# Raw Bass transformer block: VectorE filler write in the last attention tile, and the schedule of the saved first residual

A Trainium2 kernel in raw Bass, reviewed for correctness before it was run.

## The reference

~~~python
import numpy as np
import jax
import jax.numpy as jnp
def _softmax(x, axis=-1):
    return jax.nn.softmax(x, axis=axis)
def _gelu(x):
    return jax.nn.gelu(x, approximate=True)
def _silu(x):
    return jax.nn.silu(x)
def _sigmoid(x):
    return jax.nn.sigmoid(x)
def _layernorm(x, axis=-1, eps=1e-05):
    m = jnp.mean(x, axis=axis, keepdims=True)
    v = jnp.var(x, axis=axis, keepdims=True)
    return (x - m) / jnp.sqrt(v + eps)
def _scatter_add(tgt, idx, src, axis=0):
    return tgt.at[idx].add(src)
def _segment_sum(src, seg, n):
    return jax.ops.segment_sum(src, seg, n)
kernel_name = 'mk_sandwich_d1_jaxref_r8_681cf9'
def setup_inputs(seed: int=0):
    np.random.seed(seed)
    _w = jnp.asarray
    def _L0_attn_setup():
        import jax, jax.numpy as jnp
        import numpy as np
        H = 16
        NB = 64
        NH = 6
        key = jax.random.key(seed)
        k = jax.random.split(key, 6)
        E = 128
        B, S = (2, 256)
        return {'x': jax.random.normal(k[0], (B, S, E), jnp.float32), 'Wq': jax.random.normal(k[1], (E, E), jnp.float32) * E ** (-0.5), 'bq': jax.random.normal(k[2], (E,), jnp.float32) * 0.02, 'Wv': jax.random.normal(k[3], (E, E), jnp.float32) * E ** (-0.5), 'bv': jax.random.normal(k[4], (E,), jnp.float32) * 0.02, 'hyperplanes': jax.random.normal(k[5], (E // H + 1, NH), jnp.float32)}
    _L0_attn_in = _L0_attn_setup()
    def _L0_ffn_setup():
        import jax, jax.numpy as jnp
        import numpy as np
        D_IN, D_HID = (128, 512)
        def _ternary(key, shape):
            return jax.random.randint(key, shape, -1, 2).astype(jnp.float32)
        def _tlin(x, w, s):
            return jnp.einsum('bsi,oi->bso', x, w) * s
        key = jax.random.key(seed)
        ks = jax.random.split(key, 12)
        inv = lambda fan: 1.0 / np.sqrt(fan).astype(np.float32)
        return {'x': jax.random.normal(ks[0], (4, 256, D_IN), dtype=jnp.float32), 'w1_w': _ternary(ks[1], (D_HID, D_IN)), 'w1_s': jax.random.uniform(ks[2], (D_HID,), dtype=jnp.float32) * inv(D_IN), 'w2_w': _ternary(ks[3], (D_HID, D_IN)), 'w2_s': jax.random.uniform(ks[4], (D_HID,), dtype=jnp.float32) * inv(D_IN), 'h1_w': _ternary(ks[5], (D_HID, D_HID)), 'h1_s': jax.random.uniform(ks[6], (D_HID,), dtype=jnp.float32) * inv(D_HID), 'h2_w': _ternary(ks[7], (D_HID, D_HID)), 'h2_s': jax.random.uniform(ks[8], (D_HID,), dtype=jnp.float32) * inv(D_HID), 'w3_w': _ternary(ks[9], (D_IN, D_HID)), 'w3_s': jax.random.uniform(ks[10], (D_IN,), dtype=jnp.float32) * inv(D_HID)}
    _L0_ffn_in = _L0_ffn_setup()
    _d = {'L0_attn_x': _L0_attn_in['x'], 'L0_attn_Wq': _L0_attn_in['Wq'], 'L0_attn_bq': _L0_attn_in['bq'], 'L0_attn_Wv': _L0_attn_in['Wv'], 'L0_attn_bv': _L0_attn_in['bv'], 'L0_attn_hyperplanes': _L0_attn_in['hyperplanes'], 'L0_ffn_w1_w': _L0_ffn_in['w1_w'], 'L0_ffn_w1_s': _L0_ffn_in['w1_s'], 'L0_ffn_w2_w': _L0_ffn_in['w2_w'], 'L0_ffn_w2_s': _L0_ffn_in['w2_s'], 'L0_ffn_h1_w': _L0_ffn_in['h1_w'], 'L0_ffn_h1_s': _L0_ffn_in['h1_s'], 'L0_ffn_h2_w': _L0_ffn_in['h2_w'], 'L0_ffn_h2_s': _L0_ffn_in['h2_s'], 'L0_ffn_w3_w': _L0_ffn_in['w3_w'], 'L0_ffn_w3_s': _L0_ffn_in['w3_s']}
    _x0 = _d['L0_attn_x']
    _d['L0_attn_x'] = jax.random.normal(jax.random.fold_in(jax.random.key(seed), 1), (16, 512, 128), dtype=_x0.dtype)
    del _x0
    return _d
def reference(L0_attn_x, L0_attn_Wq, L0_attn_bq, L0_attn_Wv, L0_attn_bv, L0_attn_hyperplanes, L0_ffn_w1_w, L0_ffn_w1_s, L0_ffn_w2_w, L0_ffn_w2_s, L0_ffn_h1_w, L0_ffn_h1_s, L0_ffn_h2_w, L0_ffn_h2_s, L0_ffn_w3_w, L0_ffn_w3_s):
    def _L0_attn_ref(x, Wq, bq, Wv, bv, hyperplanes):
        import jax, jax.numpy as jnp
        import numpy as np
        H = 16
        NB = 64
        NH = 6
        B, S, E = x.shape
        Dh = E // H
        q = (x @ Wq.T + bq).reshape(B, S, H, Dh)
        v = (x @ Wv.T + bv).reshape(B, S, H, Dh)
        qa = jnp.concatenate([q, jnp.ones((B, S, H, 1), q.dtype)], axis=-1)
        proj = jnp.einsum('bshe,en->bshn', qa, hyperplanes)
        bits = (proj >= 0).astype(jnp.int32)
        buckets = jnp.einsum('bshn,n->bsh', bits, 2 ** jnp.arange(NH, dtype=jnp.int32))
        b_hs = buckets.transpose(0, 2, 1)
        q = q.transpose(0, 2, 1, 3)
        v = v.transpose(0, 2, 1, 3)
        scores = jnp.einsum('bhsd,bhtd->bhst', q, q) / jnp.sqrt(jnp.float32(E))
        same = (b_hs[:, :, :, None] == b_hs[:, :, None, :]).astype(scores.dtype)
        coeff = NB - 2 + same
        attn = jax.nn.softmax(scores * coeff, axis=-1)
        out = jnp.einsum('bhst,bhtd->bhsd', attn, v)
        return out.transpose(0, 2, 1, 3).reshape(B, S, E)
    def _L0_ffn_ref(x, w1_w, w1_s, w2_w, w2_s, h1_w, h1_s, h2_w, h2_s, w3_w, w3_s):
        import jax, jax.numpy as jnp
        import numpy as np
        D_IN, D_HID = (128, 512)
        def _ternary(key, shape):
            return jax.random.randint(key, shape, -1, 2).astype(jnp.float32)
        def _tlin(x, w, s):
            return jnp.einsum('bsi,oi->bso', x, w) * s
        h = jax.nn.silu(_tlin(x, w1_w, w1_s)) * _tlin(x, w2_w, w2_s)
        h = jax.nn.gelu(_tlin(h, h1_w, h1_s), approximate=False)
        h = jax.nn.gelu(_tlin(h, h2_w, h2_s), approximate=False)
        return _tlin(h, w3_w, w3_s)
    x = L0_attn_x
    x = x + _layernorm(_L0_attn_ref(_layernorm(x, axis=-1), L0_attn_Wq, L0_attn_bq, L0_attn_Wv, L0_attn_bv, L0_attn_hyperplanes), axis=-1)
    x = x + _layernorm(_L0_ffn_ref(_layernorm(x, axis=-1), L0_ffn_w1_w, L0_ffn_w1_s, L0_ffn_w2_w, L0_ffn_w2_s, L0_ffn_h1_w, L0_ffn_h1_s, L0_ffn_h2_w, L0_ffn_h2_s, L0_ffn_w3_w, L0_ffn_w3_s), axis=-1)
    return x
_drawn_inputs = setup_inputs
def setup_inputs(seed=0):
    import zlib
    import numpy as np
    out = dict(_drawn_inputs(seed))
    spreads = {}
    factors = {'L0_attn_bv': 3.199}
    for name, (base, spread) in spreads.items():
        noise = np.random.default_rng([zlib.crc32(name.encode()), seed]).standard_normal(out[name].shape)
        drawn = base * np.exp(spread * noise) if base else spread * noise
        out[name] = jnp.asarray(drawn.astype(out[name].dtype))
    for name, factor in factors.items():
        out[name] = (out[name] * factor).astype(out[name].dtype)
    return out
~~~

## The kernel before

This version failed with a data race:

~~~text
RaceCondition: Single-core race (core 0)
WRITE(rden) without proper synchronization with prior op WRITE(rden) which is DVE instruction #238, but this WRITE is only synchronized with DVE instructions through #235.
Prior Instruction I-2757 : DVE Reciprocal wait:S[o_psum]>=3 out=[dt.float32@rden_set:[[16, 128], [1, 16]]] in=[dt.float32@aux_bank_set+8:[[512, 128], [32, 16]]]  update:S[rden_done]++1
Current Instruction I-2760 : DVE Memset wait:S[coeff_done]>=64 out=[dt.float32@rden_set:[[16, 128], [1, 1]]] mode=Const constant=1065353216 
~~~

~~~python
from contextlib import ExitStack
import concourse.bass as bass
from concourse import mybir
FP32 = mybir.dt.float32
BF16 = mybir.dt.bfloat16
ALU = mybir.AluOpType
ACT = mybir.ActivationFunctionType
AXIS_X = mybir.AxisListType.X
P = 128
E = 128
H = 16
DH = E // H
NH = 6
BUCKETS = 2 ** NH
SEQ = 512
BATCH = 16
HID = 512
ST = SEQ // P
HT = HID // P
QUADS = H // 4
TILES = H * ST
QT = 4 * ST
PARTS = 3
KROWS = PARTS * PARTS * DH
VW = 32
EPS = 1e-5
MAX_LAG = 5
SUB_LAG = 7
EXP_LAG = 9
RING = 16
def sandwich_kernel(nc, x, wqT, bq, wvT, bv, hyper_blocks, hyper_bias, w1T, w2T, h1T, h2T, scales, w3T, w3_s, out):
    ctx = ExitStack()
    with ctx:
        def sb(name, shape, dt=FP32):
            return ctx.enter_context(nc.sbuf_tensor(name, shape, dt))
        def bank(name):
            return ctx.enter_context(nc.psum_tensor(name, [P, SEQ], FP32))
        def sem(name):
            return ctx.enter_context(nc.semaphore(name))
        q_scratch = nc.dram_tensor("q_scratch", [BATCH, PARTS * DH, H * SEQ], BF16, kind="Internal").ap()
        bucket_scratch = nc.dram_tensor("bucket_scratch", [BATCH, H * SEQ], BF16, kind="Internal").ap()
        wq_sb = sb("wq_sb", [P, E])
        wv_sb = sb("wv_sb", [P, E])
        bq_sb = sb("bq_sb", [P, 1])
        bv_sb = sb("bv_sb", [P, E])
        hyper_sb = sb("hyper_sb", [P, NH * H])
        hbias_sb = sb("hbias_sb", [P, NH, H])
        pow2_sb = sb("pow2_sb", [P, NH, H])
        w1_sb = sb("w1_sb", [P, HID])
        w2_sb = sb("w2_sb", [P, HID])
        h1_sb = sb("h1_sb", [P, HT, HID])
        h2_sb = sb("h2_sb", [P, HT, HID])
        w3_sb = sb("w3_sb", [P, HT, E])
        scales_sb = sb("scales_sb", [P, 4, HT])
        w3s_sb = sb("w3s_sb", [P, E])
        ident = sb("ident", [P, P])
        minus_half = sb("minus_half", [P, ST])
        x_in = sb("x_in", [P, ST, E])
        x_stats = sb("x_stats", [P, ST, 6])
        x_mv = sb("x_mv", [P, ST, 2])
        x_var = sb("x_var", [P, ST])
        x_rstd = sb("x_rstd", [P, ST])
        xnT = sb("xnT", [P, SEQ])
        qT = sb("qT", [P, SEQ])
        q_rest = xnT
        q_parts = sb("q_parts", [P, PARTS, SEQ], BF16)
        v_next = sb("v_next", [P, ST, H, DH])
        proj = sb("proj", [P, ST, NH, H])
        bcol_next = sb("bcol_next", [P, ST, H])
        brow16 = sb("brow16", [H, SEQ], BF16)
        stat_stack = sb("stat_stack", [P, 2, 4, SEQ], BF16)
        mov_stack = sb("mov_stack", [P, 2, 4, SEQ], BF16)
        brow = sb("brow", [P, 2, 4, SEQ], BF16)
        bcol = sb("bcol", [P, ST, H])
        coeff = sb("coeff", [P, 3, SEQ], BF16)
        logits = sb("logits", [P, RING, SEQ])
        rowmax = sb("rowmax", [P, TILES])
        max_row = sb("max_row", [P, 2, SEQ])
        probs = sb("probs", [P, 2, 4, ST, SEQ])
        v_pad = sb("v_pad", [P, ST, H, VW])
        oT = sb("oT", [P, SEQ])
        rden = sb("rden", [P, ST, 4])
        att = sb("att", [P, ST, E])
        x_res = sb("x_res", [P, ST, E])
        att_stats = sb("att_stats", [P, ST, 6])
        att_mv = sb("att_mv", [P, ST, 2])
        att_var = sb("att_var", [P, ST])
        att_rstd = sb("att_rstd", [P, ST])
        y1 = sb("y1", [P, ST, E])
        y1_kept = sb("y1_kept", [P, ST, E])
        end_stats = sb("end_stats", [P, ST, 6])
        end_mv = sb("end_mv", [P, ST, 2])
        end_var = sb("end_var", [P, ST])
        end_rstd = sb("end_rstd", [P, ST])
        ynT = sb("ynT", [P, SEQ])
        hid_a = sb("hid_a", [P, HT, SEQ])
        hid_b = sb("hid_b", [P, HT, SEQ])
        ffn = sb("ffn", [P, ST, E])
        s_bank = [bank(f"s_bank{n}") for n in range(3)]
        max_bank = bank("max_bank")
        f_bank = [bank(f"f_bank{n}") for n in range(2)]
        pv_bank = bank("pv_bank")
        aux_bank = bank("aux_bank")
        weights_in = sem("weights_in")
        stacks_clear = sem("stacks_clear")
        consts_made = sem("consts_made")
        x_loaded = sem("x_loaded")
        x_stats_done = sem("x_stats_done")
        x_mv_done = sem("x_mv_done")
        x_var_done = sem("x_var_done")
        x_rstd_done = sem("x_rstd_done")
        xn_done = sem("xn_done")
        xnT_psum = sem("xnT_psum")
        xnT_done = sem("xnT_done")
        q_psum = sem("q_psum")
        q_done = sem("q_done")
        v_psum = sem("v_psum")
        v_next_done = sem("v_next_done")
        proj_psum = sem("proj_psum")
        proj_done = sem("proj_done")
        bits_done = sem("bits_done")
        bcol_next_done = sem("bcol_next_done")
        brow_psum = sem("brow_psum")
        brow_done = sem("brow_done")
        q_part_steps = sem("q_part_steps")
        scratch_written = sem("scratch_written")
        stack_loaded = [sem(f"stack_loaded{n}") for n in range(2)]
        bcol_done = sem("bcol_done")
        v_pad_done = sem("v_pad_done")
        scores_psum = sem("scores_psum")
        coeff_done = sem("coeff_done")
        logits_done = sem("logits_done")
        max_psum = sem("max_psum")
        max_row_done = sem("max_row_done")
        below_max_done = sem("below_max_done")
        probs_done = sem("probs_done")
        pv_psum = sem("pv_psum")
        oT_done = sem("oT_done")
        o_psum = sem("o_psum")
        rden_done = sem("rden_done")
        att_done = sem("att_done")
        x_res_loaded = sem("x_res_loaded")
        att_stats_done = sem("att_stats_done")
        att_mv_done = sem("att_mv_done")
        att_var_done = sem("att_var_done")
        att_rstd_done = sem("att_rstd_done")
        normed_done = sem("normed_done")
        y1_done = sem("y1_done")
        y1_kept_done = sem("y1_kept_done")
        end_stats_done = sem("end_stats_done")
        end_mv_done = sem("end_mv_done")
        end_var_done = sem("end_var_done")
        end_rstd_done = sem("end_rstd_done")
        end_normed_done = sem("end_normed_done")
        yn_done = sem("yn_done")
        ynT_psum = sem("ynT_psum")
        ynT_done = sem("ynT_done")
        w1_psum = sem("w1_psum")
        gate_done = sem("gate_done")
        w2_psum = sem("w2_psum")
        h0_done = sem("h0_done")
        h1_psum = sem("h1_psum")
        h1_done = sem("h1_done")
        h2_psum = sem("h2_psum")
        h2_done = sem("h2_done")
        w3_psum = sem("w3_psum")
        ffn_done = sem("ffn_done")
        y2_done = sem("y2_done")
        out_stored = sem("out_stored")
        waited = sem("waited")
        WEIGHT_DMAS = 13
        x_view = x.rearrange("b (s p) e -> b p s e", p=P)
        out_view = out.rearrange("b (s p) e -> b p s e", p=P)
        def apart(eng):
            eng.sem_inc(waited, 1)
        def begun(b):
            return not isinstance(b, int) or b > 0
        def stages(eng, iteration):
            iteration(-1, project=True, attend=False, feed=False, finish=False)
            iteration(0, project=True, attend=True, feed=False, finish=False)
            iteration(1, project=True, attend=True, feed=True, finish=False)
            with eng.Fori(2, BATCH - 1) as i:
                iteration(i, project=True, attend=True, feed=True, finish=True)
            iteration(BATCH - 1, project=False, attend=True, feed=True, finish=True)
            iteration(BATCH, project=False, attend=False, feed=True, finish=True)
            iteration(BATCH + 1, project=False, attend=False, feed=False, finish=True)
        block = ctx.enter_context(nc.Block())
        @block.sync
        def _(sp):
            sp.dma_start(x_in[:], x_view[0]).then_inc(x_loaded, 16)
            for dst, src in (
                (wq_sb[:], wqT), (bq_sb[:], bq.rearrange("(p a) -> p a", a=1)),
                (wv_sb[:], wvT), (bv_sb[:], bv.rearrange("(a e) -> a e", a=1).broadcast_to([P, E])),
                (hyper_sb[:], hyper_blocks),
                (hbias_sb[:].rearrange("p n h -> p (n h)"),
                 hyper_bias.rearrange("(a e) -> a e", a=1).broadcast_to([P, NH * H])),
                (w1_sb[:], w1T), (w2_sb[:], w2T),
                (h1_sb[:], h1T.rearrange("(k p) n -> p k n", p=P)),
                (h2_sb[:], h2T.rearrange("(k p) n -> p k n", p=P)),
                (scales_sb[:], scales),
                (w3_sb[:], w3T.rearrange("(k p) n -> p k n", p=P)),
                (w3s_sb[:], w3_s.rearrange("(a e) -> a e", a=1).broadcast_to([P, E])),
            ):
                sp.dma_start(dst, src).then_inc(weights_in, 16)
            def load_stacks(b, quad):
                slot = quad % 2
                cols = slice(quad * 4 * SEQ, (quad + 1) * 4 * SEQ)
                for i in range(PARTS):
                    sp.dma_start(mov_stack[i * PARTS * DH:(i + 1) * PARTS * DH, slot].rearrange("p h n -> p (h n)"),
                                 q_scratch[b][:, cols]).then_inc(stack_loaded[slot], 16)
                    for j in range(PARTS):
                        row = (i * PARTS + j) * DH
                        sp.dma_start(stat_stack[row:row + DH, slot].rearrange("p h n -> p (h n)"),
                                     q_scratch[b][i * DH:(i + 1) * DH, cols]).then_inc(stack_loaded[slot], 16)
                sp.dma_start(brow[:, slot].rearrange("p h n -> p (h n)"),
                             bucket_scratch[b:b + 1, cols].broadcast_to([P, 4 * SEQ])
                             if isinstance(b, int) else
                             bucket_scratch[bass.ds(b, 1), cols].broadcast_to([P, 4 * SEQ])
                             ).then_inc(stack_loaded[slot], 16)
            def store_output(g):
                sp.wait_ge(y2_done, g + 1)
                apart(sp)
                sp.dma_start(out_view[g], ffn[:]).then_inc(out_stored, 16)
            def iteration(i, project, attend, feed, finish):
                p, b, f, g = i + 1, i, i - 1, i - 2
                if attend and project:
                    sp.wait_ge(xnT_psum, p)
                    apart(sp)
                    sp.dma_start(x_in[:], x_view[p]).then_inc(x_loaded, 16)
                if attend:
                    sp.wait_ge(logits_done, b * TILES + QT)
                    apart(sp)
                    load_stacks(b, 2)
                    if feed:
                        sp.wait_ge(ynT_psum, f + 1)
                        apart(sp)
                    sp.dma_start(x_res[:], x_view[b]).then_inc(x_res_loaded, 16)
                    sp.wait_ge(logits_done, b * TILES + 2 * QT)
                    apart(sp)
                    load_stacks(b, 3)
                if finish:
                    store_output(g)
                if project:
                    sp.wait_ge(q_part_steps, 4 * (p + 1))
                    apart(sp)
                    sp.wait_ge(brow_done, p + 1)
                    apart(sp)
                    for c in range(PARTS):
                        sp.dma_start(q_scratch[p][c * DH:(c + 1) * DH, :].rearrange("d (h n) -> (d h) n", h=H),
                                     q_parts[:, c, :]).then_inc(scratch_written, 16)
                    sp.dma_start(bucket_scratch[p].rearrange("(h n) -> h n", h=H), brow16[:]).then_inc(scratch_written, 16)
                    sp.wait_ge(scratch_written, 4 * 16 * (p + 1))
                    apart(sp)
                    if not attend:
                        sp.wait_ge(stacks_clear, 3)
                    for quad in (0, 1):
                        if attend:
                            sp.wait_ge(logits_done, b * TILES + (quad + 3) * QT)
                            apart(sp)
                        load_stacks(p, quad)
                if finish and project:
                    sp.wait_ge(out_stored, 16 * (g + 1))
                    apart(sp)
            stages(sp, iteration)
            sp.wait_ge(out_stored, 16 * BATCH)
        @block.tensor
        def _(pe):
            pe.wait_ge(weights_in, 16 * WEIGHT_DMAS)
            pe.wait_ge(consts_made, 4)
            def scores(b, k):
                h, t = divmod(k, ST)
                quad, hh = divmod(h, 4)
                if k % QT == 0:
                    pe.wait_ge(stack_loaded[quad % 2], 16 * 13 * (2 * b + quad // 2 + 1))
                if begun(b) or k >= 3:
                    pe.wait_ge(logits_done, b * TILES + (k - 2 if k >= 3 else (0, -2, -1)[k]))
                nc.tensor.matmul(s_bank[k % 3][:], stat_stack[:, quad % 2, hh, t * P:(t + 1) * P],
                                 mov_stack[:, quad % 2, hh, :], start=True, stop=True).then_inc(scores_psum, 1)
            def spread_maxima(b, h):
                pe.wait_ge(logits_done, b * TILES + (h + 1) * ST)
                if begun(b) or h:
                    pe.wait_ge(max_row_done, b * H + h)
                for t in range(ST):
                    last = nc.tensor.transpose(max_bank[:, t * P:(t + 1) * P],
                                               rowmax[:, h * ST + t:h * ST + t + 1].broadcast_to([P, P]), ident[:])
                last.then_inc(max_psum, 1)
            def weigh_values(b, quad):
                if quad == 0:
                    pe.wait_ge(v_pad_done, b + 1)
                pe.wait_ge(probs_done, b * (TILES // 2) + (quad + 1) * QT // 2)
                if begun(b) or quad:
                    pe.wait_ge(oT_done, b * QUADS + quad)
                for j in range(ST):
                    for hh in range(4):
                        last = nc.tensor.matmul(pv_bank[hh * VW:(hh + 1) * VW, :], v_pad[:, j, quad * 4 + hh, :],
                                                probs[:, quad % 2, hh, j, :], start=(j == 0), stop=(j == ST - 1))
                last.then_inc(pv_psum, 1)
            def transpose_output(b, quad, project):
                pe.wait_ge(oT_done, b * QUADS + quad + 1)
                if quad == 0 and project:
                    pe.wait_ge(proj_done, b + 2)
                elif quad == 1 and project:
                    pe.wait_ge(brow_done, b + 2)
                elif begun(b) or quad:
                    pe.wait_ge(att_done, b * QUADS + quad)
                for t in range(ST):
                    last = nc.tensor.transpose(aux_bank[:, t * P:(t + 1) * P], oT[:, t * P:(t + 1) * P], ident[:])
                last.then_inc(o_psum, 1)
            def project_step(p, k, attend):
                if k == 17:
                    pe.wait_ge(xn_done, p + 1)
                    if begun(p - 1):
                        pe.wait_ge(att_done, (p - 1) * QUADS)
                    for t in range(ST):
                        last = nc.tensor.transpose(aux_bank[:, t * P:(t + 1) * P], x_in[:, t, :], ident[:])
                    last.then_inc(xnT_psum, 1)
                if k == 20:
                    pe.wait_ge(xnT_done, p + 1)
                    nc.tensor.matmul(aux_bank[:], wq_sb[:], xnT[:], start=True, stop=True).then_inc(q_psum, 1)
                if k == 22:
                    pe.wait_ge(q_done, p + 1)
                    for t in range(ST):
                        last = nc.tensor.matmul(aux_bank[:, t * P:(t + 1) * P], xnT[:, t * P:(t + 1) * P], wv_sb[:],
                                                start=True, stop=True)
                    last.then_inc(v_psum, 1)
                if k == 24:
                    pe.wait_ge(v_next_done, p + 1)
                    for t in range(ST):
                        last = nc.tensor.matmul(aux_bank[:, t * NH * H:(t + 1) * NH * H], qT[:, t * P:(t + 1) * P],
                                                hyper_sb[:], start=True, stop=True)
                    last.then_inc(proj_psum, 1)
                if k == 33:
                    pe.wait_ge(bcol_next_done, p + 1)
                    if attend:
                        pe.wait_ge(att_done, (p - 1) * QUADS + 1)
                    for t in range(ST):
                        last = nc.tensor.transpose(aux_bank[0:H, t * P:(t + 1) * P], bcol_next[:, t, :], ident[:])
                    last.then_inc(brow_psum, 1)
            def hidden(w, hin, j, k, done):
                last = nc.tensor.matmul(f_bank[j % 2][:], w[:, k, j * P:(j + 1) * P], hin[:, k, :],
                                        start=(k == 0), stop=(k == HT - 1))
                if k == HT - 1:
                    last.then_inc(done, 1)
            def feed_step(f, k, finish):
                if k == 29:
                    pe.wait_ge(yn_done, f + 1)
                    if finish:
                        pe.wait_ge(ffn_done, f)
                    for t in range(ST):
                        last = nc.tensor.transpose(f_bank[0][:, t * P:(t + 1) * P], x_res[:, t, :], ident[:])
                    last.then_inc(ynT_psum, 1)
                for pair in range(2):
                    if k == 31 + 5 * pair:
                        pe.wait_ge(ynT_done, f + 1)
                        if pair:
                            pe.wait_ge(h0_done, f * HT + 2)
                        for j in (0, 1):
                            last = nc.tensor.matmul(f_bank[j][:], w1_sb[:, (2 * pair + j) * P:(2 * pair + j + 1) * P],
                                                    ynT[:], start=True, stop=True)
                        last.then_inc(w1_psum, 1)
                    if k == 34 + 5 * pair:
                        pe.wait_ge(gate_done, 2 * f + pair + 1)
                        for j in (0, 1):
                            last = nc.tensor.matmul(f_bank[j][:], w2_sb[:, (2 * pair + j) * P:(2 * pair + j + 1) * P],
                                                    ynT[:], start=True, stop=True)
                        last.then_inc(w2_psum, 1)
                if k == 41:
                    pe.wait_ge(h0_done, f * HT + 4)
                if k == 52:
                    pe.wait_ge(h1_done, f * HT + 2)
                if 41 <= k < 49 or 52 <= k < 60:
                    n = k - 41 if k < 52 else k - 44
                    hidden(h1_sb, hid_a, n // HT, n % HT, h1_psum)
            def finish_step(g, k):
                if k == 0:
                    pe.wait_ge(h1_done, g * HT + 4)
                if k == 11:
                    pe.wait_ge(h2_done, g * HT + 2)
                if 0 <= k < 8 or 11 <= k < 19:
                    n = k if k < 11 else k - 3
                    hidden(h2_sb, hid_b, n // HT, n % HT, h2_psum)
                if 22 <= k < 22 + ST:
                    t = k - 22
                    if t == 0:
                        pe.wait_ge(h2_done, g * HT + 4)
                    for j in range(HT):
                        last = nc.tensor.matmul(f_bank[0][:, t * P:(t + 1) * P], hid_a[:, j, t * P:(t + 1) * P],
                                                w3_sb[:, j, :], start=(j == 0), stop=(j == HT - 1))
                    if t == ST - 1:
                        last.then_inc(w3_psum, 1)
            def iteration(i, project, attend, feed, finish):
                for k in range(TILES):
                    if attend:
                        scores(i, k)
                    if k % ST == MAX_LAG % ST:
                        if k >= MAX_LAG and attend:
                            spread_maxima(i, (k - MAX_LAG) // ST)
                        if k < MAX_LAG and feed:
                            spread_maxima(i - 1, H - 1)
                    if k % QT == 9:
                        if k >= QT and attend:
                            weigh_values(i, k // QT - 1)
                        if k < QT and feed:
                            weigh_values(i - 1, QUADS - 1)
                    if k % QT == 12:
                        if k >= QT and attend:
                            transpose_output(i, k // QT - 1, project)
                        if k < QT and feed:
                            transpose_output(i - 1, QUADS - 1, project)
                    if project:
                        project_step(i + 1, k, attend)
                    if finish:
                        finish_step(i - 2, k)
                    if feed:
                        feed_step(i - 1, k, finish)
            stages(pe, iteration)
        @block.vector
        def _(dve):
            for n in range(NH):
                last = nc.vector.memset(pow2_sb[:, n, :], float(2 ** n))
            last.then_inc(consts_made, 1)
            dve.wait_ge(weights_in, 16 * WEIGHT_DMAS)
            dve.wait_ge(consts_made, 4)
            def coefficients(b, k):
                h, t = divmod(k, ST)
                nc.vector.tensor_scalar(coeff[:, k % 3, :], brow[:, h // 4 % 2, h % 4, :], bcol[:, t, h:h + 1],
                                        float(BUCKETS - 2), ALU.is_equal, ALU.add).then_inc(coeff_done, 1)
            def attend_tile(b, k):
                dve.wait_ge(scores_psum, b * TILES + k + 1)
                dve.wait_ge(coeff_done, b * TILES + k + 1)
                if k % 2 == 0 and (begun(b) or k >= RING):
                    dve.wait_ge(probs_done, b * (TILES // 2) + (k - RING) // 2 + 1)
                if k + 1 < TILES:
                    if (k + 1) % QT == 0:
                        quad = (k + 1) // QT
                        dve.wait_ge(stack_loaded[quad % 2], 16 * 13 * (2 * b + quad // 2 + 1))
                    coefficients(b, k + 1)
                else:
                    nc.vector.memset(rden[:, 0, 0:1], 1.0)
                nc.vector.tensor_tensor_reduce(
                    out=logits[:, k % RING, :], in0=s_bank[k % 3][:], in1=coeff[:, k % 3, :], scale=float(E) ** -0.5,
                    scalar=-3.0e38, op0=ALU.mult, op1=ALU.max, accum_out=rowmax[:, k:k + 1]).then_inc(logits_done, 1)
            def moments(src, stats, mv, stats_done, mv_done, step, n):
                if step == 0:
                    for t in range(ST):
                        last = nc.vector.bn_stats(stats[:, t, :], src[:, t, :])
                    last.then_inc(stats_done, 1)
                else:
                    dve.wait_ge(stats_done, n)
                    apart(dve)
                    for t in range(ST):
                        last = nc.vector.bn_aggr(mv[:, t, :], stats[:, t, :])
                    last.then_inc(mv_done, 1)
            def normalise(dst, src, mv, rstd, done):
                for t in range(ST):
                    last = nc.vector.tensor_scalar(dst[:, t, :], src[:, t, :], mv[:, t, 0:1], rstd[:, t:t + 1],
                                                   ALU.subtract, ALU.mult)
                last.then_inc(done, 1)
            def output_step(b, quad, step):
                o4 = aux_bank[:].rearrange("p (t h w) -> p t h w", t=ST, w=VW)
                if step == 0:
                    dve.wait_ge(o_psum, b * QUADS + quad + 1)
                    nc.vector.reciprocal(rden[:].unsqueeze(3), o4[:, :, :, DH:DH + 1]).then_inc(rden_done, 1)
                else:
                    dve.wait_ge(rden_done, b * QUADS + quad + 1)
                    nc.vector.tensor_tensor(
                        att[:, :, quad * 4 * DH:(quad + 1) * 4 * DH].rearrange("p t (h d) -> p t h d", d=DH),
                        o4[:, :, :, 0:DH], rden[:].unsqueeze(3).broadcast_to([P, ST, 4, DH]),
                        ALU.mult).then_inc(att_done, 1)
            def project_step(p, k):
                if k == 1:
                    dve.wait_ge(x_loaded, 16 * (p + 1))
                    moments(x_in, x_stats, x_mv, x_stats_done, x_mv_done, 0, p + 1)
                if k == 2:
                    moments(x_in, x_stats, x_mv, x_stats_done, x_mv_done, 1, p + 1)
                if k == 4:
                    dve.wait_ge(x_rstd_done, p + 1)
                    normalise(x_in, x_in, x_mv, x_rstd, xn_done)
                if k == 23:
                    dve.wait_ge(v_psum, p + 1)
                    nc.vector.tensor_tensor(v_next[:].rearrange("p t h d -> p t (h d)"),
                                            aux_bank[:].rearrange("p (t e) -> p t e", t=ST),
                                            bv_sb[:].unsqueeze(1).broadcast_to([P, ST, E]), ALU.add).then_inc(v_next_done, 1)
                if k == 25:
                    dve.wait_ge(proj_psum, p + 1)
                    nc.vector.tensor_tensor(proj[:].rearrange("p t n h -> p t (n h)"),
                                            aux_bank[:, 0:ST * NH * H].rearrange("p (t e) -> p t e", t=ST),
                                            hbias_sb[:].rearrange("p n h -> p (n h)").unsqueeze(1).broadcast_to([P, ST, NH * H]),
                                            ALU.add).then_inc(proj_done, 1)
                if k == 26:
                    dve.wait_ge(proj_done, p + 1)
                    nc.vector.scalar_tensor_tensor(out=proj[:].rearrange("p t n h -> p t (n h)"),
                                                   in0=proj[:].rearrange("p t n h -> p t (n h)"), scalar=0.0,
                                                   in1=pow2_sb[:].rearrange("p n h -> p (n h)").unsqueeze(1).broadcast_to([P, ST, NH * H]),
                                                   op0=ALU.is_ge, op1=ALU.mult).then_inc(bits_done, 1)
                if k == 28:
                    dve.wait_ge(bits_done, p + 1)
                    nc.vector.reduce_sum(bcol_next[:], proj[:].rearrange("p t n h -> p t h n"), AXIS_X).then_inc(bcol_next_done, 1)
                if k == 29:
                    dve.wait_ge(q_part_steps, 4 * p + 1)
                    nc.vector.tensor_tensor(q_rest[:], qT[:], q_parts[:, 0, :], ALU.subtract).then_inc(q_part_steps, 1)
                if k == 34:
                    dve.wait_ge(q_part_steps, 4 * p + 3)
                    nc.vector.tensor_tensor(q_parts[:, 2, :], q_rest[:], q_parts[:, 1, :],
                                            ALU.subtract).then_inc(q_part_steps, 1)
            def feed_step(f, k):
                if k == 16:
                    dve.wait_ge(att_done, QUADS * (f + 1))
                    moments(att, att_stats, att_mv, att_stats_done, att_mv_done, 0, 2 * f + 1)
                if k == 17:
                    moments(att, att_stats, att_mv, att_stats_done, att_mv_done, 1, 2 * f + 1)
                if k == 19:
                    dve.wait_ge(att_rstd_done, 2 * f + 1)
                    normalise(y1, att, att_mv, att_rstd, normed_done)
                if k == 20:
                    dve.wait_ge(normed_done, f + 1)
                    dve.wait_ge(x_res_loaded, 16 * (f + 1))
                    nc.vector.tensor_tensor(y1[:], y1[:], x_res[:], ALU.add).then_inc(y1_done, 1)
                if k == 21:
                    dve.wait_ge(y1_done, f + 1)
                    moments(y1, att_stats, att_mv, att_stats_done, att_mv_done, 0, 2 * f + 2)
                if k == 22:
                    moments(y1, att_stats, att_mv, att_stats_done, att_mv_done, 1, 2 * f + 2)
                if k == 24:
                    dve.wait_ge(att_rstd_done, 2 * f + 2)
                    normalise(x_res, y1, att_mv, att_rstd, yn_done)
                for pair in range(2):
                    if k == 35 + 5 * pair:
                        dve.wait_ge(w2_psum, 2 * f + pair + 1)
                        for j in (0, 1):
                            nc.vector.scalar_tensor_tensor(
                                out=hid_a[:, 2 * pair + j, :], in0=f_bank[j][:],
                                scalar=scales_sb[:, 1, 2 * pair + j:2 * pair + j + 1],
                                in1=hid_a[:, 2 * pair + j, :], op0=ALU.mult, op1=ALU.mult).then_inc(h0_done, 1)
            def finish_step(g, k):
                if k == 18:
                    nc.vector.tensor_copy(y1_kept[:], y1[:]).then_inc(y1_kept_done, 1)
                if k == 27:
                    dve.wait_ge(w3_psum, g + 1)
                    if isinstance(g, int) and g:
                        dve.wait_ge(out_stored, 16 * g)
                    nc.vector.tensor_tensor(ffn[:], f_bank[0][:].rearrange("p (t e) -> p t e", t=ST),
                                            w3s_sb[:].unsqueeze(1).broadcast_to([P, ST, E]), ALU.mult).then_inc(ffn_done, 1)
                if k == 30:
                    dve.wait_ge(ffn_done, g + 1)
                    moments(ffn, end_stats, end_mv, end_stats_done, end_mv_done, 0, g + 1)
                if k == 31:
                    moments(ffn, end_stats, end_mv, end_stats_done, end_mv_done, 1, g + 1)
                if k == 33:
                    dve.wait_ge(end_rstd_done, g + 1)
                    normalise(ffn, ffn, end_mv, end_rstd, end_normed_done)
                if k == 36:
                    dve.wait_ge(end_normed_done, g + 1)
                    dve.wait_ge(y1_kept_done, g + 1)
                    nc.vector.tensor_tensor(ffn[:], ffn[:], y1_kept[:], ALU.add).then_inc(y2_done, 1)
            def iteration(i, project, attend, feed, finish):
                if attend:
                    dve.wait_ge(bcol_next_done, i + 1)
                    nc.vector.tensor_copy(bcol[:], bcol_next[:]).then_inc(bcol_done, 1)
                    dve.wait_ge(stack_loaded[0], 16 * 13 * (2 * i + 1))
                    dve.wait_ge(bcol_done, i + 1)
                    coefficients(i, 0)
                for k in range(TILES):
                    if attend:
                        attend_tile(i, k)
                    if k % QT in (14, 15):
                        if k >= QT and attend:
                            output_step(i, k // QT - 1, k % QT - 14)
                        if k < QT and feed:
                            output_step(i - 1, QUADS - 1, k % QT - 14)
                    if project:
                        project_step(i + 1, k)
                    if finish:
                        finish_step(i - 2, k)
                    if feed:
                        feed_step(i - 1, k)
            stages(dve, iteration)
        @block.gpsimd
        def _(pool):
            nc.gpsimd.memset(ident[:], 0.0).then_inc(consts_made, 1)
            nc.gpsimd.memset(minus_half[:], -0.5).then_inc(consts_made, 1)
            nc.gpsimd.memset(v_pad[:], 0.0).then_inc(stacks_clear, 1)
            nc.gpsimd.memset(stat_stack[:], 0.0).then_inc(stacks_clear, 1)
            nc.gpsimd.memset(mov_stack[:], 0.0).then_inc(stacks_clear, 1)
            pool.wait_ge(stacks_clear, 3)
            nc.gpsimd.memset(v_pad[:, :, :, DH:DH + 1], 1.0).then_inc(stacks_clear, 1)
            pool.wait_ge(consts_made, 1)
            nc.gpsimd.affine_select(out=ident[:], in_=ident[:], compare_op=ALU.not_equal, fill=1.0, base=0,
                                    pattern=[[-1, P]], channel_multiplier=1).then_inc(consts_made, 1)
            pool.wait_ge(consts_made, 4)
            def rstd(mv, var, out_, ready, var_done, done, n):
                pool.wait_ge(ready, n)
                apart(pool)
                nc.gpsimd.tensor_scalar(var[:], mv[:, :, 1], EPS, 1.0, ALU.add, ALU.mult).then_inc(var_done, 1)
                pool.wait_ge(var_done, n)
                apart(pool)
                nc.gpsimd.tensor_tensor(out_[:], var[:], minus_half[:], ALU.pow).then_inc(done, 1)
            def subtract(b, k):
                h, t = divmod(k, ST)
                if t == 0:
                    pool.wait_ge(max_row_done, b * H + h + 1)
                pool.wait_ge(logits_done, b * TILES + k + 1)
                nc.gpsimd.tensor_tensor(logits[:, k % RING, :], max_row[:, h % 2, :], logits[:, k % RING, :],
                                        ALU.subtract).then_inc(below_max_done, 1)
            def iteration(i, project, attend, feed, finish):
                p, b, f, g = i + 1, i, i - 1, i - 2
                for k in range(TILES):
                    if k >= SUB_LAG and attend:
                        subtract(b, k - SUB_LAG)
                    if k < SUB_LAG and feed:
                        subtract(f, k - SUB_LAG + TILES)
                    if project and k == 3:
                        rstd(x_mv, x_var, x_rstd, x_mv_done, x_var_done, x_rstd_done, p + 1)
                    if finish and k == 32:
                        rstd(end_mv, end_var, end_rstd, end_mv_done, end_var_done, end_rstd_done, g + 1)
                    if feed and k == 18:
                        rstd(att_mv, att_var, att_rstd, att_mv_done, att_var_done, att_rstd_done, 2 * f + 1)
                    if feed and k == 23:
                        rstd(att_mv, att_var, att_rstd, att_mv_done, att_var_done, att_rstd_done, 2 * f + 2)
            stages(pool, iteration)
        @block.scalar
        def _(act):
            act.wait_ge(weights_in, 16 * WEIGHT_DMAS)
            def copy_maxima(b, h):
                act.wait_ge(max_psum, b * H + h + 1)
                nc.scalar.copy(max_row[:, h % 2, :], max_bank[:]).then_inc(max_row_done, 1)
            def exponential(b, k):
                h, t = divmod(k, ST)
                act.wait_ge(below_max_done, b * TILES + k + 2)
                nc.scalar.activation(probs[:, h // 4 % 2, h % 4, t:t + 2, :], logits[:, k % RING:k % RING + 2, :],
                                     ACT.Exp, scale=-1.0).then_inc(probs_done, 1)
            def copy_output(b, quad):
                act.wait_ge(pv_psum, b * QUADS + quad + 1)
                if begun(b) or quad:
                    act.wait_ge(o_psum, b * QUADS + quad)
                nc.scalar.copy(oT[:], pv_bank[:]).then_inc(oT_done, 1)
            def project_step(p, k):
                if k == 18:
                    act.wait_ge(xnT_psum, p + 1)
                    nc.scalar.copy(xnT[:], aux_bank[:]).then_inc(xnT_done, 1)
                if k == 21:
                    act.wait_ge(q_psum, p + 1)
                    nc.scalar.activation(qT[:], aux_bank[:], ACT.Identity, bias=bq_sb[:]).then_inc(q_done, 1)
                if k == 27:
                    act.wait_ge(q_done, p + 1)
                    if begun(p):
                        act.wait_ge(scratch_written, 4 * 16 * p)
                    nc.scalar.copy(q_parts[:, 0, :], qT[:]).then_inc(q_part_steps, 1)
                if k == 31:
                    act.wait_ge(q_part_steps, 4 * p + 2)
                    nc.scalar.copy(q_parts[:, 1, :], q_rest[:]).then_inc(q_part_steps, 1)
                if k == 35:
                    act.wait_ge(brow_psum, p + 1)
                    nc.scalar.copy(brow16[:], aux_bank[0:H, :]).then_inc(brow_done, 1)
            def gelus(f, first, psum, dst, scale, done):
                act.wait_ge(psum, f * HT + first + 2)
                for j in (first, first + 1):
                    nc.scalar.activation(dst[:, j, :], f_bank[j % 2][:], ACT.Gelu,
                                         scale=scales_sb[:, scale, j:j + 1]).then_inc(done, 1)
            def feed_step(f, k):
                if k == 30:
                    act.wait_ge(ynT_psum, f + 1)
                    nc.scalar.copy(ynT[:], f_bank[0][:]).then_inc(ynT_done, 1)
                for pair in range(2):
                    if k == 32 + 5 * pair:
                        act.wait_ge(w1_psum, 2 * f + pair + 1)
                        for j in (0, 1):
                            last = nc.scalar.activation(hid_a[:, 2 * pair + j, :], f_bank[j][:], ACT.Silu,
                                                        scale=scales_sb[:, 0, 2 * pair + j:2 * pair + j + 1])
                        last.then_inc(gate_done, 1)
                if k in (49, 60):
                    gelus(f, 0 if k == 49 else 2, h1_psum, hid_b, 2, h1_done)
            def finish_step(g, k):
                if k in (8, 19):
                    gelus(g, 0 if k == 8 else 2, h2_psum, hid_a, 3, h2_done)
            def iteration(i, project, attend, feed, finish):
                for k in range(TILES):
                    if k % ST == (MAX_LAG + 1) % ST:
                        if k > MAX_LAG and attend:
                            copy_maxima(i, (k - MAX_LAG - 1) // ST)
                        if k < MAX_LAG and feed:
                            copy_maxima(i - 1, H - 1)
                    if k % 2 == EXP_LAG % 2:
                        if k >= EXP_LAG and attend:
                            exponential(i, k - EXP_LAG)
                        if k < EXP_LAG and feed:
                            exponential(i - 1, k - EXP_LAG + TILES)
                    if k % QT == 10:
                        if k >= QT and attend:
                            copy_output(i, k // QT - 1)
                        if k < QT and feed:
                            copy_output(i - 1, QUADS - 1)
                    if k == 13 and attend:
                        act.wait_ge(v_next_done, i + 1)
                        if begun(i):
                            act.wait_ge(pv_psum, i * QUADS)
                        act.wait_ge(stacks_clear, 4)
                        nc.scalar.copy(v_pad[:, :, :, 0:DH], v_next[:]).then_inc(v_pad_done, 1)
                    if project:
                        project_step(i + 1, k)
                    if finish:
                        finish_step(i - 2, k)
                    if feed:
                        feed_step(i - 1, k)
            stages(act, iteration)
def kernel(L0_attn_x, L0_attn_Wq, L0_attn_bq, L0_attn_Wv, L0_attn_bv, L0_attn_hyperplanes, L0_ffn_w1_w, L0_ffn_w1_s,
           L0_ffn_w2_w, L0_ffn_w2_s, L0_ffn_h1_w, L0_ffn_h1_s, L0_ffn_h2_w, L0_ffn_h2_s, L0_ffn_w3_w, L0_ffn_w3_s):
    import numpy as np
    from concourse import bacc
    from concourse.bass_utils import run_bass_kernel_spmd
    flat = np.ascontiguousarray
    wq = flat(np.asarray(L0_attn_Wq).reshape(H, DH, E).transpose(1, 0, 2).reshape(E, E).T)
    bq = flat(np.asarray(L0_attn_bq).reshape(H, DH).T.reshape(E))
    planes = np.asarray(L0_attn_hyperplanes)
    blocks = np.zeros((DH, H, NH, H), planes.dtype)
    bias = np.zeros((NH, H), planes.dtype)
    for h in range(H):
        blocks[:, h, :, h] = planes[:DH]
        bias[:, h] = planes[DH]
    scales = np.stack([np.asarray(s).reshape(HT, P) for s in (L0_ffn_w1_s, L0_ffn_w2_s, L0_ffn_h1_s, L0_ffn_h2_s)])
    scales = scales.transpose(2, 0, 1)
    arrays = {
        "x": flat(L0_attn_x), "wqT": wq, "bq": bq, "wvT": flat(np.asarray(L0_attn_Wv).T), "bv": flat(L0_attn_bv),
        "hyper_blocks": blocks.reshape(E, NH * H), "hyper_bias": bias.reshape(NH * H),
        "w1T": flat(np.asarray(L0_ffn_w1_w).T), "w2T": flat(np.asarray(L0_ffn_w2_w).T),
        "h1T": flat(np.asarray(L0_ffn_h1_w).T), "h2T": flat(np.asarray(L0_ffn_h2_w).T), "scales": flat(scales),
        "w3T": flat(np.asarray(L0_ffn_w3_w).T), "w3_s": flat(L0_ffn_w3_s),
    }
    nc = bacc.Bacc("TRN2", target_bir_lowering=False, num_devices=1)
    args = {n: nc.dram_tensor(f"in_{n}", a.shape, mybir.dt.from_np(a.dtype), kind="ExternalInput").ap()
            for n, a in arrays.items()}
    out = nc.dram_tensor("out", (BATCH, SEQ, E), FP32, kind="ExternalOutput").ap()
    sandwich_kernel(nc, **args, out=out)
    result = run_bass_kernel_spmd(nc, [{f"in_{n}": a for n, a in arrays.items()}], core_ids=[0])
    return result.results[0]["out"]
~~~

## The change

The kernel pipelines a bucketed-attention and FFN block over 16 batches on five engines with hand-placed semaphores. This revision gives the filler memset in the last tile of a batch its own one-column buffer instead of `rden`. It also moves the copy of `y1` into `y1_kept` two steps earlier and makes the static iterations wait for the previous output sum. Both changes are meant to order every VectorE reuse of a buffer by a semaphore.

~~~diff
--- before.py
+++ after.py
@@ -79,8 +79,9 @@
         probs = sb("probs", [P, 2, 4, ST, SEQ])
         v_pad = sb("v_pad", [P, ST, H, VW])
         oT = sb("oT", [P, SEQ])
         rden = sb("rden", [P, ST, 4])
+        spare = sb("spare", [P, 1])
         att = sb("att", [P, ST, E])
         x_res = sb("x_res", [P, ST, E])
         att_stats = sb("att_stats", [P, ST, 6])
         att_mv = sb("att_mv", [P, ST, 2])
@@ -435,9 +436,9 @@
                         quad = (k + 1) // QT
                         dve.wait_ge(stack_loaded[quad % 2], 16 * 13 * (2 * b + quad // 2 + 1))
                     coefficients(b, k + 1)
                 else:
-                    nc.vector.memset(rden[:, 0, 0:1], 1.0)
+                    nc.vector.memset(spare[:], 1.0)
                 nc.vector.tensor_tensor_reduce(
                     out=logits[:, k % RING, :], in0=s_bank[k % 3][:], in1=coeff[:, k % 3, :], scale=float(E) ** -0.5,
                     scalar=-3.0e38, op0=ALU.mult, op1=ALU.max, accum_out=rowmax[:, k:k + 1]).then_inc(logits_done, 1)
             def moments(src, stats, mv, stats_done, mv_done, step, n):
@@ -532,9 +533,11 @@
                                 out=hid_a[:, 2 * pair + j, :], in0=f_bank[j][:],
                                 scalar=scales_sb[:, 1, 2 * pair + j:2 * pair + j + 1],
                                 in1=hid_a[:, 2 * pair + j, :], op0=ALU.mult, op1=ALU.mult).then_inc(h0_done, 1)
             def finish_step(g, k):
-                if k == 18:
+                if k == 16:
+                    if isinstance(g, int) and g:
+                        dve.wait_ge(y2_done, g)
                     nc.vector.tensor_copy(y1_kept[:], y1[:]).then_inc(y1_kept_done, 1)
                 if k == 27:
                     dve.wait_ge(w3_psum, g + 1)
                     if isinstance(g, int) and g:
~~~

## The check

The check is the build for the chip, then a run in the instruction-level simulator with its race detector on. The run must end, and the outputs must be finite and agree with the reference within bounds. The ways it can end:

A. it passes
B. a data race: two accesses to the same memory (SBUF, PSUM or DRAM) that nothing orders, a PSUM bank conflict among them
C. a semaphore race: a wait that different increments can meet, or an increment or clear that is not ordered with a wait and can change what the wait sees
D. deadlock or hang: instructions wait on each other for ever, whether the build finds the cycle, the simulator stops, or the run times out
E. NaN or inf turns up in an output or on the way
F. wrong values: finite, but they differ from the reference by more than the check allows
G. a read of memory that was never written or still holds another tile's data, or an access out of bounds
H. the build refuses the kernel: no space, an operand or instruction that the hardware rules do not allow, or a check of the builder such as low-precision accumulation
I. the chip stops the program with an error

## The review, before the run

VectorE has to prove its own ordering. `attend_tile(b, k)` waits for `coeff_done` of `coefficients(k)`, which is issued in tile k-1 ahead of that tile's reduce and steps. At step k, all VectorE work through step k-2 is therefore covered. Work from step k-1 needs its own semaphore. The old report agrees: the wait covered instructions through #235, and the `rden` reciprocal at step 62 was #238.

**`spare`.** It is written once per batch and never read. The next write is 64 tiles later, so it is covered. `rden` is now written only by `reciprocal`. At k=14 of iteration 16, which has no attend tiles, the last `rden` reader is quad 2's multiply at k=63. `o_psum` orders the two, because PE waits `att_done >= b*4+3` before that transpose.

**`y1`: copy, then overwrite.** The copy is at k=16 and `normalise(y1, ...)` at k=19.
- With attend, coefficient 19 is issued at k=18, after the copy.
- In iteration 16, `bn_stats` at k=16 follows the copy and increments `att_stats_done`, which VectorE waits on at k=17.
- At k=18 the copy would have had neither cover.

**`y1_kept`: read at k=36, next write at k=16.**
- In the loop, the coefficient waits of tiles 38 onward cover it.
- In static iterations 15, 16 and 17, g is 13, 14 and 15. `y2_done >= g` is met by the sum of batch g-1 one iteration earlier, so the wait cannot hang.
- Iteration 17 has neither attend nor feed, so it needs this wait.

**`ffn`.** VectorE writes it at k=27 while the previous store may still be reading. In the loop, SP waits `out_stored` before it issues the next `x_in` load, and VectorE waits `x_loaded` at k=1. Static trips wait `out_stored >= 16*g`.

**`aux_bank`.** Each write waits on the previous reader:
- k=12: `att_done` 4(i-1)+3
- k=17: `att_done` 4i
- k=20, 22, 24: `xnT_done`, `q_done`, `v_next_done`
- k=28: `proj_done`
- k=33: `att_done` 4i+1
- k=44: `brow_done`
- k=60: `att_done` 4i+2

Iteration 15 does not project and takes the `att_done` branch throughout.

**`f_bank`.** h2 waits `h1_done`, w3 waits `h2_done` +4, the ynT transpose waits `ffn_done >= f` with f = g+1, w2 waits `gate_done`, and the second pair waits `h0_done` +2. The two `hidden` groups of a pair accumulate in separate banks. The w3 groups share one bank but run to completion in turn.

**Rings.**
- `s_bank` at k=0, 1, 2 last held tiles 63, 61, 62, matching offsets 0, -2, -1.
- `logits` at k=0 needs probs count 32b-7, the pair starting at tile 48.
- `coeff[0]` across a batch boundary is covered by `bcol_done`.
- `max_row` at k=14 is covered by `exponential(2)`, which waits `below_max_done` 4.
- `probs` reuse follows `copy_output`, which waits `pv_psum`.

**DMA buffers.** `x_in` waits `xnT_psum`, `x_res` waits `ynT_psum`, the stacks wait `logits_done`, and `q_parts` and `brow16` wait `scratch_written`. `stack_loaded` reaches the full 13 increments of 16 before the same slot is loaded again.

**Progress.** The tight chains all resolve. One is VectorE k=24 → Pool k=23 → ScalarE k=22 → PE k=21, which needs only `logits` through tile 19. Another is PE k=29 → VectorE k=27 → PE k=25.

**Space.** SBUF comes to about 210.4 kB per partition against the usable space of about 208 KiB that the Trainium skill page "SBUF — State Buffer" gives. The extra column fits.

**Numerics.** Three bf16 parts give nine products, close to fp32. Coefficients 62 and 63 and buckets up to 63 are exact in bf16. The row maximum is used for columns of a symmetric score matrix, so denominators stay near 1 or above. `v_pad` and rows 72–127 of the stacks are zeroed. Residual risks are a sign flip of a `proj` value near zero and the accuracy of Gelu and Silu.

**Least trusted place.** The tail iterations 16 and 17 deserve the least trust. VectorE loses the coefficient waits there, and the old run never reached them or the feed and finish code. Each reuse found there has an explicit chain.

Chances: A 0.77, B 0.10, C 0.02, D 0.03, E 0.01, F 0.04, G 0.01, H 0.01, I 0.01.

Forecast: A

## The result

The version passed the check.

## Why

**The old fault.** The failing memset waited `S[coeff_done]>=64`. In `attend_tile` that value is `b * TILES + k + 1` with b=0 and k=63. The reciprocal it met waited `S[o_psum]>=3`, which is quad 2 of batch 0, issued at k=62.

`coefficients(0, 63)` is issued at the start of step 62, ahead of the reduce and the reciprocal of that step. A wait on it covers VectorE work through step 61 and not the reciprocal.

**`spare`.** The memset now writes a column that nothing reads. Its next write comes 64 tiles later, behind many `coeff_done` waits. `rden` is left with one writer, `reciprocal`, and one reader, the multiply one step later behind `rden_done`.

Ordering alone would not have repaired the old line. The memset of `rden[:, 0, 0:1]` at k=63 came before quad 2's multiply in the same step. Had it only waited for `rden_done`, it would have replaced the reciprocals of head 8 in the first 128 tokens with 1.0. That variant was not run.

**`y1`.** The feed part rewrites `y1` at k=19 with `normalise(y1, att, att_mv, att_rstd, normed_done)`.
- With the copy at k=16, `coefficients(17+1)`, issued at k=17, follows it, so the wait at k=18 already covers it.
- Iteration 16 has no attend part. There `finish_step` comes before `feed_step`, so `bn_stats` at k=16 follows the copy, and `dve.wait_ge(stats_done, n)` at k=17 covers it.
- At k=18, coefficient 19 is issued before the copy, and `att_rstd_done` descends from VectorE work at k=17. Neither covers the copy. The detector's answer to that read followed by a write was not run.

**`y1_kept`.** The sum at k=36 reads it and the next copy writes it at k=16 of the following iteration. Where the iteration that reads it attends, its coefficient waits from k=38 onward cover this, also for the copy in iteration 16.

Iteration 17 has neither attend nor feed, so the copy is VectorE's first instruction there. Only `dve.wait_ge(y2_done, g)` orders it after the sum of batch 14. With g=15 the wait needs 15 increments, and batches 0 to 14 supply exactly 15. They stand earlier in the same instruction stream, so the wait cannot hang.

**`rden` in the tail.** Quad 3 of batch 15 is transposed in iteration 16. The first two branches of `transpose_output` are for quads 0 and 1, so for quad 3 PE takes `pe.wait_ge(att_done, b * QUADS + quad)` before the transpose. Quad 3's reciprocal waits on that transpose through `o_psum`, so it follows quad 2's multiply.

**What the runs settle.** The earlier run stopped VectorE in iteration 0, before any of its feed or finish code. The passing run covers the whole program under the race detector and compares the outputs. It does not show whether the move of the copy or the new wait is needed, since no run without them reached that code. It gives no numerical margin either.

## On a chip

The simulator pass leaves speed on a chip open, and no chip run of this kernel is shown. The cover that one `coeff_done` increment gives to all earlier VectorE work also rests on that work finishing in order; the detector's report credits it that way, but nothing shown measures it on silicon.

## The review in hindsight

The forecast was right. The deciding step was the rule that at step k "all VectorE work through step k-2 is therefore covered", taken from where `coefficients(k)` is issued. The review then applied it to each moved access and looked separately at the iterations where those waits vanish. That led it to the `bn_stats` wait in iteration 16 and to `y2_done` in iteration 17.

One omission is real. The review treated the old memset only as an ordering fault. It stood between quad 2's reciprocal at k=62 and the multiply at k=63, so in program order it also overwrote a value still needed. Saying so would have shown why the filler write had to leave `rden` and an added wait would not have been enough. The forecast does not depend on this.

## What to carry to other kernels

In raw code, work out how far each wait on an engine's own semaphore reaches back, and test every buffer reuse on that engine against it; the earlier run failed on a reuse one step too recent. Repeat the test for prologue and tail iterations, where the instructions that carried those waits may be absent. When a filler write races, also ask whether it overwrites a value that a later instruction still reads, because a semaphore would order such a write without making it right.
